# A change to a kernel

A Trainium2 kernel in raw Bass for eight cores. Each change is traced through the code before it is run; then its result is given, and at the end why.

## The inputs

From the reference program:

~~~python
kernel_name = 'mk_metaformer_d1_conv_nhwc384_1a5eb8'
_drawn_inputs = setup_inputs
def setup_inputs(seed: int = 0):
    np.random.seed(seed)
    _w = jnp.asarray
    def _rec_inputs():
        import jax
        import jax.numpy as jnp
        _gk = jax.random.key(seed)
        x = -0.0005963 + 1.001 * jax.random.normal(jax.random.fold_in(_gk, 1), (8, 32, 32, 384), jnp.float32)
        return x
    x = _rec_inputs()
    def _L0_conv_setup():
        import jax, jax.numpy as jnp
        import numpy as np
        B, H, W, DIM = (8, 32, 32, 384)
        HEAD_DIM = 32
        NUM_HEADS = DIM // HEAD_DIM
        ATTN_DIM = NUM_HEADS * HEAD_DIM
        GP_NUM = 20
        key = jax.random.key(seed)
        k1, k2, k3, k4 = jax.random.split(key, 4)
        x = jax.random.normal(k1, (B, H, W, DIM), dtype=jnp.float32)
        W_qkv = jax.random.normal(k2, (DIM, 3 * ATTN_DIM), dtype=jnp.float32) * DIM ** (-0.5)
        gp_w = jax.random.normal(k3, (GP_NUM, DIM), dtype=jnp.float32) * DIM ** (-0.5)
        t_param = jnp.ones((1,), dtype=jnp.float32)
        W_proj = jax.random.normal(k4, (ATTN_DIM, DIM), dtype=jnp.float32) * ATTN_DIM ** (-0.5)
        return {'x': x, 'W_qkv': W_qkv, 'gp_w': gp_w, 't_param': t_param, 'W_proj': W_proj}
    _L0_conv_all = _L0_conv_setup()
    _L0_conv_in = {k: v for k, v in _L0_conv_all.items() if k in ('W_qkv', 'gp_w', 't_param', 'W_proj', )}
    del _L0_conv_all
    def _L0_ffn_setup():
        import jax, jax.numpy as jnp
        import numpy as np
        D_MODEL = 384
        D_FF = 1536
        key = jax.random.key(seed)
        k_x, k1, k2, k3, k4 = jax.random.split(key, 5)
        std = 0.02
        return {'x': jax.random.normal(k_x, (16, 2048, D_MODEL), dtype=jnp.float32), 'c_fc_1': std * jax.random.normal(k1, (1536, 32), dtype=jnp.float32), 'c_fc_2': std * jax.random.normal(k2, (1, 12), dtype=jnp.float32), 'c_proj_1': std * jax.random.normal(k3, (32, 1536), dtype=jnp.float32), 'c_proj_2': std * jax.random.normal(k4, (12, 1), dtype=jnp.float32)}
    _L0_ffn_all = _L0_ffn_setup()
    _L0_ffn_in = {k: v for k, v in _L0_ffn_all.items() if k in ('c_fc_1', 'c_fc_2', 'c_proj_1', 'c_proj_2', )}
    del _L0_ffn_all
    return {
        "x": x,
        "L0_conv_W_qkv": _L0_conv_in["W_qkv"],
        "L0_conv_gp_w": _L0_conv_in["gp_w"],
        "L0_conv_t_param": _L0_conv_in["t_param"],
        "L0_conv_W_proj": _L0_conv_in["W_proj"],
        "L0_ffn_c_fc_1": _L0_ffn_in["c_fc_1"],
        "L0_ffn_c_fc_2": _L0_ffn_in["c_fc_2"],
        "L0_ffn_c_proj_1": _L0_ffn_in["c_proj_1"],
        "L0_ffn_c_proj_2": _L0_ffn_in["c_proj_2"],
    }
def setup_inputs(seed=0):
    import zlib
    import numpy as np
    out = dict(_drawn_inputs(seed))
    spreads = {}
    factors = {'L0_conv_gp_w': 8.0,
     'L0_ffn_c_fc_1': 8.0,
     'L0_ffn_c_fc_2': 8.0,
     'L0_ffn_c_proj_1': 8.0,
     'L0_ffn_c_proj_2': 8.0}
    for name, (base, spread) in spreads.items():
        noise = np.random.default_rng([zlib.crc32(name.encode()), seed]).standard_normal(out[name].shape)
        drawn = base * np.exp(spread * noise) if base else spread * noise
        out[name] = jnp.asarray(drawn.astype(out[name].dtype))
    for name, factor in factors.items():
        out[name] = (out[name] * factor).astype(out[name].dtype)
    return out
~~~

## The kernel

This version passes the check below. Parts that the changes do not touch are left out, as marked.

~~~python
from contextlib import ExitStack
import concourse.bass as bass
from concourse import mybir
F32 = mybir.dt.float32
F32R = mybir.dt.float32r
ALU = mybir.AluOpType
ACT = mybir.ActivationFunctionType
X = mybir.AxisListType.X
P = 128
CORES = 8
TOK, DIM = 1024, 384
HEAD_DIM, GP_NUM, FF = 32, 20, 1536
HEADS = DIM // HEAD_DIM
HG = P // HEAD_DIM
GROUPS = HEADS // HG
KC = DIM // P
TT = TOK // P
CH = 512
NC = TOK // CH
KRON = 32
KIN = DIM // KRON
FB = FF // P
NT = HG * TT
SCALE = float(HEAD_DIM) ** -0.5
SPLIT = 3 * HEAD_DIM
AUG = SPLIT + 2
TILES = HEADS * TT
LAG = 13
AV_LAG = 2
AV_RUN = 2
RING, COPIES, VALUES, G_SLOTS = 6, 3, 4, 2
AV_PARTS = P // HEAD_DIM
AV_W = TOK // AV_PARTS
PIECES = 4
PIECE = TOK // PIECES
S_BANK, ST_BANK, GG_BANK, AV_BANK, SIDE_BANK = 0, 2, 4, 6, 7
CHUNK = 2
CHUNKS = TT // CHUNK
CW = CHUNK * P
TILE_BANKS = (0, 2)
Z_BANK, H_BANKS, P_BANK = 4, (1, 5, 6, 7), 3
PAIRS, HIDDEN = FB // 2, 12
WIDE = DIM + KRON
BY_HAND = 2
DRAIN = TILES - LAG
FILL = LAG - 1
assert FILL % 3 == 0
LOGIT_BANKS = (SIDE_BANK, AV_BANK)
WARM = (12, 4, 6)
QK0 = (("q", 0), ("k", 0), ("k", 1), ("q", 1))
def qk0_count(what, half):
    return QK0.index((what, half)) + 1
def qk0_bank(what, half):
    return 6 * half + (what == "k")
def xt_bank(t):
    return t if t < 6 else t - 4
def over(first, steps, pieces=6):
    return tuple(first + i * steps // pieces for i in range(pieces))
def every_other(first, steps, pieces=6):
    return tuple(first + 2 * (i * steps // pieces) for i in range(pieces))
def scores_first(s):
    return LAG < s <= TILES and s % 2 == 0
SIDE = [
    ("v", 0, 0, over(0, 2)), ("g", 0, 0, (2,)), ("g", 0, 1, (4,)), ("v", 0, 1, over(3, 3)),
    ("q", 1, 0, over(6, 3)), ("lse", 0, 0, (9,)), ("q", 1, 1, over(10, 3)), ("logit", 1, 0, (14,)), ("logit", 1, 1, (16,)),
    ("lse", 1, 0, (17,)), ("k", 1, 0, every_other(18, 2)), ("k", 1, 1, every_other(22, 2)), ("lse", 2, 0, (25,)),
    ("v", 1, 0, every_other(26, 3)), ("g", 1, 0, (32,)), ("lse", 3, 0, (33,)), ("g", 1, 1, (34,)),
    ("v", 1, 1, every_other(36, 3)), ("lse", 4, 0, (41,)), ("q", 2, 0, every_other(42, 2)),
    ("q", 2, 1, every_other(46, 2)), ("lse", 5, 0, (49,)), ("k", 2, 0, every_other(50, 2)),
    ("k", 2, 1, every_other(54, 2)), ("lse", 6, 0, (57,)), ("logit", 2, 0, (58,)), ("logit", 2, 1, (60,)),
    ("v", 2, 0, every_other(62, 2)), ("lse", 7, 0, (65,)), ("g", 2, 0, (66,)), ("g", 2, 1, (68,)),
    ("v", 2, 1, every_other(70, 2)), ("lse", 8, 0, (73,)),
    ("proj", 0, 0, (74, 74)), ("proj", 0, 1, (76, 76)), ("proj", 0, 2, (78, 78)), ("proj", 0, 3, (80, 80)), ("lse", 9, 0, (81,)),
    ("proj", 1, 4, (82, 82, 84, 84)), ("proj", 1, 5, (86, 86, 88, 88)), ("lse", 10, 0, (89,)),
    ("proj", 1, 6, (90, 90, 92, 92)), ("proj", 1, 7, (94, 94, 96, 96)), ("lse", 11, 0, (97,)),
    ("proj", 2, 0, (100, 100)), ("proj", 2, 1, (104, 104)),
]
W_PART_STEPS, FC1_AT = 7, 9
X_PART_AT, X_PART_STEPS = 18, 7
GW_EXP, GW_SUM, GW_NORM = (1, 18, 62), (2, 19, 63), (3, 20, 64)
FILL_TURNS = 6
SPLIT_FROM = {("q", 2): 48, ("k", 2): 52}
TAKE_Z, TAKE_MLP = (4, 9, 15), (8, 14, 20)
FOLDED = TT - CHUNK
PROJECT_AT, BACK_AT = (3, 5, 8), (11, 17, 23)
TURN_AT = {5: (2, 3), 10: (4,), 11: (5,), 16: (6,), 17: (7,)}
OUT_AT = {9: (0, 1, 2), 15: (3, 4, 5), 21: (6, 7, 8)}
STEPS = TILES + LAG + AV_LAG + 2
def s_bank(s):
    return (S_BANK, GG_BANK, ST_BANK)[s % 3] if s < FILL else S_BANK
def s_at(step):
    return [s for s in range(TILES) if (max(s - 2, 0) if s <= FILL else s - 1) == step]
def st_bank(j):
    return ST_BANK if j <= DRAIN else (ST_BANK, GG_BANK, S_BANK)[(j - 1 - DRAIN) % 3]
def gg_bank(j):
    return GG_BANK if j <= DRAIN else (GG_BANK, S_BANK, ST_BANK)[(j - DRAIN) % 3]
def side_turn(what, g, part):
    return [item[:3] for item in SIDE].index((what, g, part))
def shares():
    return [(g, t) for what, g, t, _ in SIDE if what == "proj"]
def share_of(g):
    return ((0,), (0, 1), (1,))[g]
def side_bank(turn):
    return AV_BANK if turn < FILL_TURNS and turn % 2 else SIDE_BANK
def turns_before(turn):
    return sum(side_bank(n) == side_bank(turn) for n in range(turn))
def side_done(what, g, part):
    return SIDE[side_turn(what, g, part)][3][-1] + 1
def split_step(what, g, piece):
    if g == 0:
        return side_done(what, g, piece // 2)
    return max(side_done(what, g, piece // 2) + 1 + piece % 2, SPLIT_FROM.get((what, g), 0) + piece)
def splits_at(step):
    return [(what, g, piece) for what in "qkg" for g in range(GROUPS) for piece in range(PIECES)
            if (g > 0 or what == "g") and split_step(what, g, piece) == step]
def metaformer_layer(nc, x, w_qkv, w_proj, w_proj_last, gp_blocks, t_param, fc1, fc2, p1, p2_blocks, p2, out):
    x_t = x.rearrange("(t p) c -> t p c", p=P)
    out_t = out.rearrange("(t p) c -> t p c", p=P)
    with ExitStack() as ctx:
        def sb(name, shape, dt=F32):
            return ctx.enter_context(nc.sbuf_tensor(name, shape, dt))
        def sem(name):
            return ctx.enter_context(nc.semaphore(name))
# ... lines 124 to 140 left out
        attn_t = sb("attn_t", [P, GROUPS, TOK])
# ... lines 142 to 152 left out
        q_st = sb("q_st", [AUG, HG, TOK], F32R)
        k_st = sb("k_st", [AUG, HG, TOK], F32R)
        ga_st = sb("ga_st", [SPLIT, G_SLOTS, TOK], F32R)
        gb_st = sb("gb_st", [SPLIT, G_SLOTS, TOK], F32R)
        gw = sb("gw", [P, NT, HEAD_DIM])
        gmax, gsum, grec = sb("gmax", [P, NT]), sb("gsum", [P, NT]), sb("grec", [P, NT])
        v_s = sb("v_s", [P, 2, TOK])
        neg_s = sb("neg_s", [P, COPIES, TOK])
        neg_max, row_sum = sb("neg_max", [P, TILES]), sb("row_sum", [P, TILES])
        log_sum, neg_lse = sb("log_sum", [P, TILES]), sb("neg_lse", [P, TILES])
        lse_hi, lse_lo = sb("lse_hi", [TT, P], F32R), sb("lse_lo", [TT, P], F32R)
        attn = sb("attn", [P, RING, TOK])
        csum, crec = sb("csum", [P, TILES]), sb("crec", [P, TILES])
        vc = sb("vc", [P, VALUES, HEAD_DIM])
        o_s = sb("o_s", [P, 2, AV_W])
        attn_flat = attn[:, :, :].rearrange("p r n -> p (r n)")
        xn = attn_flat[:, 0:TT * DIM].rearrange("p (t c) -> p t c", c=DIM)
        fc1_raw = attn_flat[:, TT * DIM:TT * DIM + FF]
        hidden_s = attn_flat[:, 0:HIDDEN * CH].rearrange("p (f n) -> p f n", n=CH)
        w_work = attn_flat[:, 0:3 * TOK]
        w_blocks = w_work[:, 0:KC * DIM].rearrange("p (k j i) -> p k j i", k=KC, i=KIN)
        w_rows = w_work[:, 0:KC * DIM].rearrange("p (a i) -> p a i", i=KIN)
        w_halves = w_work[:, KC * DIM:KC * DIM + 6 * KC * KRON].rearrange("p (a i) -> p a i", i=6)
        w_thirds = w_work[:, KC * DIM + 6 * KC * KRON:KC * DIM + 9 * KC * KRON].rearrange("p (a i) -> p a i", i=3)
        w_pair = w_work[:, KC * DIM + 9 * KC * KRON:KC * DIM + 10 * KC * KRON]
        z4 = g_hi[:, :].rearrange("p (t r j) -> p t r j", r=P // KRON, j=KRON)
        x_work = wqkv[:, 0, :, :, :].rearrange("p w k n -> p (w k n)")
        x_blocks = x_work[:, 0:DIM].rearrange("p (j i) -> p j i", i=KIN)
        x_halves = x_work[:, DIM:DIM + 6 * KRON].rearrange("p (j i) -> p j i", i=6)
        x_thirds = x_work[:, DIM + 6 * KRON:DIM + 9 * KRON].rearrange("p (j i) -> p j i", i=3)
        x_pair = x_work[:, DIM + 9 * KRON:DIM + 10 * KRON]
        part_s = q_src[:, 0:2 * WIDE].rearrange("p (i c) -> p i c", c=WIDE)
        mlp_part = o_s
        spread = kg_src[:, 0:2 * DIM].rearrange("p (i j k) -> p i j k", i=2, k=KIN)
        ps = ctx.enter_context(nc.psum_tensor("ps", [P, 8, CH], F32))
        def wide(bank):
            return ps[:, bank:bank + NC, :].rearrange("p a n -> p (a n)")
        x_loaded = [sem(f"x_loaded{i}") for i in range(TT)]
        qk0_in, qkv_in, v_in, fc1_in = sem("qk0_in"), sem("qkv_in"), sem("v_in"), sem("fc1_in")
        gp_in, weights_in, t_in = sem("gp_in"), sem("weights_in"), sem("t_in")
        last_attn = [sem(f"last_attn{c}") for c in range(AV_PARTS)]
        last_in, centred_ok, x_part_ok, x_part_step = (
            sem("last_in"), sem("centred_ok"), sem("x_part_ok"), sem("x_part_step"))
        first_in, wproj_in, w_part_step, wide_ok = sem("first_in"), sem("wproj_in"), sem("w_part_step"), sem("wide_ok")
        ident_ok, const_ok, ones_ok = sem("ident_ok"), sem("const_ok"), sem("ones_ok")
        t_neg, t_exp, t_act, t_dve, fc1_ok = sem("t_neg"), sem("t_exp"), sem("t_act"), sem("t_dve"), sem("fc1_ok")
        x_stat, x_var_ok, x_rstd_ok, xn_ok, xt_mm, xt_ok = (
            sem("x_stat"), sem("x_var_ok"), sem("x_rstd_ok"), sem("xn_ok"), sem("xt_mm"), sem("xt_ok"))
        qk0_mm, qk0_hi, qk0_lo, q0_whole = sem("qk0_mm"), sem("qk0_hi"), sem("qk0_lo"), sem("q0_whole")
        logit0_mm, logit0_ok = sem("logit0_mm"), sem("logit0_ok")
        side_mm, side_free, alt_free = sem("side_mm"), sem("side_free"), sem("alt_free")
        split_hi, q_split, k_split, g_split = sem("split_hi"), sem("q_split"), sem("k_split"), sem("g_split")
        stacked = [sem(f"stacked{h}") for h in range(HG)]
        g_stacked = [sem(f"g_stacked{h}") for h in range(G_SLOTS)]
        g_exp, g_rec, g_ok = sem("g_exp"), sem("g_rec"), sem("g_ok")
        s_mm, s_max, s_exp, s_log, lse_ok, lse_hi_ok = (
            sem("s_mm"), sem("s_max"), sem("s_exp"), sem("s_log"), sem("lse_ok"), sem("lse_hi_ok"))
        lse_in = [sem(f"lse_in{h}") for h in range(HG)]
        st_mm, st_exp, gg_mm, a_ok = sem("st_mm"), sem("st_exp"), sem("gg_mm"), sem("a_ok")
        c_ok, vc_ok, av_mm, av_ev = sem("c_ok"), sem("vc_ok"), sem("av_mm"), sem("av_ev")
        attn_in = [sem("attn_in0"), sem("attn_in1")]
        part_ok = sem("part_ok")
        pj_mm, y_ok, y_stat, y_var_ok, y_rstd_ok = (
            sem("pj_mm"), sem("y_ok"), sem("y_stat"), sem("y_var_ok"), sem("y_rstd_ok"))
        z_hi_ok, z4_ok, z_mm, z_ok = sem("z_hi_ok"), sem("z4_ok"), sem("z_mm"), sem("z_ok")
        h_mm, h_ok, p_mm, p_ev, e_mm = sem("h_mm"), sem("h_ok"), sem("p_mm"), sem("p_ev"), sem("e_mm")
        out_ok, spread_ok, fold_ok, last_vc_ok = sem("out_ok"), sem("spread_ok"), sem("fold_ok"), sem("last_vc_ok")
        stored = sem("stored")
        dve_step, pool_step = sem("dve_step"), sem("pool_step")
        def wait_turn(engine, what, g, part):
            engine.wait_ge(side_mm, side_turn(what, g, part) + 1)
        def wait_taken(engine, what, g, part):
            turn = side_turn(what, g, part)
            engine.wait_ge(freed(turn), turns_before(turn) + 1)
        def freed(turn):
            return side_free if side_bank(turn) == SIDE_BANK else alt_free
        def stacked_by(hd):
            g, h = divmod(hd, HG)
            return 6 * 16 * (g + 1) - (3 * 16 if h == 0 else 0)
        def turns_at(s):
            return [item[:3] for item in SIDE if item[3][-1] + 1 == s]
        block = ctx.enter_context(nc.Block())
        @block.sync
        def _(sp):
            for t in range(0, TT, 2):
                sp.dma_start(y[:, t, 0:DIM], x_t[t]).then_inc(x_loaded[t], 16)
            sp.wait_ge(const_ok, 2)
            sp.dma_start(k_st[SPLIT:AUG, :, :].bitcast(F32), ones[:, :]).then_inc(ones_ok, 16)
            for t in (TT - 2, TT - 1):
                sp.wait_ge(x_loaded[t], 16)
# ... lines 243 to 246 left out
            sp.dma_start(wqkv[:, 1, :, :, :], w_qkv[:, 1, :, :, :]).then_inc(qkv_in, 16)
            def stack(parts, dst, rows, slot, signal, places=range(3)):
                for r in places:
                    sp.dma_start(dst[HEAD_DIM * r:HEAD_DIM * (r + 1), slot, :].bitcast(F32),
                                 parts[r][rows, :].bitcast(F32)).then_inc(signal, 16)
            def rows_of(hd):
                return slice(HEAD_DIM * (hd % HG), HEAD_DIM * (hd % HG + 1))
            def stack_q(hd, places=range(3)):
                stack((q_hi, q_hi, q_lo), q_st, rows_of(hd), hd % HG, stacked[hd % HG], places)
            def stack_k(hd, places=range(3)):
                stack((k_hi, k_lo, k_hi), k_st, rows_of(hd), hd % HG, stacked[hd % HG], places)
            def restack_q(hd):
                sp.wait_ge(q_split, hd // HG)
                sp.wait_ge(st_mm, TT * (hd - HG + 1))
                stack_q(hd)
            def restack_k(hd):
                sp.wait_ge(k_split, hd // HG)
                stack_k(hd)
            def stack_g(hd):
                sp.wait_ge(g_split, hd // HG + 1)
                if hd >= G_SLOTS:
                    sp.wait_ge(gg_mm, TT * (hd - G_SLOTS + 1))
                stack((g_hi, g_hi, g_lo), ga_st, rows_of(hd), hd % G_SLOTS, g_stacked[hd % G_SLOTS])
                stack((g_hi, g_lo, g_hi), gb_st, rows_of(hd), hd % G_SLOTS, g_stacked[hd % G_SLOTS])
            def load_lse(hd):
                for r, part in enumerate((lse_hi, lse_lo)):
                    if r == 0:
                        sp.wait_ge(lse_hi_ok, hd + 1)
                    else:
                        wait_taken(sp, "lse", hd, 0)
                    sp.dma_start(q_st[SPLIT + r:SPLIT + r + 1, hd % HG, :].bitcast(F32).rearrange("o (t n) -> o t n", n=P),
                                 part[:, :].bitcast(F32)).then_inc(lse_in[hd % HG], 16)
            def load_attn(hd):
                sp.wait_ge(av_ev, hd + 1)
                for c in range(BY_HAND * P // AV_W if hd == HEADS - 1 else 0, AV_PARTS):
                    sp.dma_start(attn_t[rows_of(hd), hd // HG, c * AV_W:(c + 1) * AV_W],
                                 o_s[HEAD_DIM * c:HEAD_DIM * (c + 1), hd % 2, :]).then_inc(last_attn[c] if hd == HEADS - 1 else attn_in[hd % 2], 16)
            def load_last(_):
                sp.wait_ge(wide_ok, 1)
                for c in range(AV_PARTS):
                    sp.dma_start(w_last[HEAD_DIM * c:HEAD_DIM * (c + 1), DIM:WIDE],
                                 wproj[P - HEAD_DIM:P, KC - 1, DIM:WIDE]).then_inc(last_in, 16)
            def stack_first_q(half, signal):
                cols = slice(half * CH, (half + 1) * CH)
                sp.wait_ge(qk0_hi, qk0_count("q", half))
                for r, part in enumerate((q_hi, q_hi, q_lo)):
                    if part is q_lo:
                        sp.wait_ge(qk0_lo, qk0_count("q", half))
                    sp.dma_start(q_st[HEAD_DIM * r:HEAD_DIM * (r + 1), 0, cols].bitcast(F32),
                                 part[rows_of(0), cols].bitcast(F32)).then_inc(signal, 16)
            def stack_both(hd):
                stack_q(hd)
                stack_k(hd)
# ... lines 300 to 326 left out
            def store(a, b):
                sp.dma_start(out_t[a:b].rearrange("t p c -> p t c"), y[:, a:b, 0:DIM]).then_inc(stored, 16)
# ... lines 329 to 336 left out
        def _(pool):
# ... lines 338 to 348 left out
            pool.wait_ge(fold_ok, 1)
            pool.tensor_tensor(fold[:, :], fold_half[:, 0, :], fold_half[:, 1, :], ALU.add).then_inc(fold_ok, 1)
            pool.memset(gw[:, :, :], 0.0).then_inc(const_ok, 1)
            pool.memset(ones[:, :], 1.0).then_inc(const_ok, 1)
            for t in range(TT):
                pool.wait_ge(x_stat, t + 1)
                pool.tensor_tensor(x_var[:, t:t + 1], x_stats_s[:, t, 7:8], eps1[:, :], ALU.add).then_inc(x_var_ok, 1)
                pool.wait_ge(x_var_ok, t + 1)
                pool.tensor_tensor(x_rstd[:, t:t + 1], x_var[:, t:t + 1], minus_half[:, :],
# ... lines 358 to 361 left out
            def rest_of_fc1(r):
                rows_r = slice(KRON * r, KRON * (r + 1))
                pool.tensor_tensor(fc1_s[rows_r, :], attn_flat[rows_r, TT * DIM:TT * DIM + FF],
                                   fc1_s[rows_r, :].bitcast(F32), ALU.subtract).then_inc(fc1_ok, 1)
            splits = [0]
            def split(whole, hi, lo, piece, done):
                cols = slice(piece * PIECE, (piece + 1) * PIECE)
                pool.tensor_copy(hi[:, cols], whole[:, cols]).then_inc(split_hi, 1)
                splits[0] += 1
                pool.wait_ge(split_hi, splits[0])
                last = pool.tensor_tensor(lo[:, cols], whole[:, cols], hi[:, cols].bitcast(F32), ALU.subtract)
                if piece == PIECES - 1:
                    last.then_inc(done, 1)
            def split_piece(what, g, piece):
                if piece % 2 == 0:
                    wait_taken(pool, what, g, piece // 2)
                if piece == 0 and g > 0:
                    if what == "g":
                        for slot in range(G_SLOTS):
                            pool.wait_ge(g_stacked[slot], 6 * 16 * (HG // G_SLOTS) * g)
                    else:
                        for h in range(HG):
# ... lines 384 to 390 left out
            def w_part(n):
# ... lines 392 to 400 left out
                if n == 1:
                    pool.tensor_tensor(w_halves, w_rows[:, :, 0:6], w_rows[:, :, 6:12], ALU.add).then_inc(w_part_step, 1)
                elif n == 2:
                    pool.tensor_tensor(w_thirds, w_halves[:, :, 0:3], w_halves[:, :, 3:6], ALU.add).then_inc(w_part_step, 1)
                elif n == 3:
                    pool.tensor_tensor(w_pair, w_thirds[:, :, 0], w_thirds[:, :, 1], ALU.add).then_inc(w_part_step, 1)
                elif n == 4:
                    pool.tensor_tensor(m, w_pair.rearrange("p (k j) -> p k j", k=KC),
                                       w_thirds[:, :, 2].rearrange("p (k j) -> p k j", k=KC), ALU.add).then_inc(w_part_step, 1)
                elif n == 5:
                    pool.wait_ge(centred_ok, 3)
# ... lines 412 to 416 left out
            def weigh_g(g, these):
                n = these.stop - these.start
                pool.tensor_tensor(gw[:, these, 0:GP_NUM], gw[:, these, 0:GP_NUM],
                                   grec[:, these].unsqueeze(2).broadcast_to([P, n, GP_NUM]), ALU.mult).then_inc(g_ok, 1)
            def x_part(t, n):
                if t == 0 and n == 0:
# ... lines 423 to 432 left out
                elif n == 1:
                    pool.tensor_tensor(x_halves, x_blocks[:, :, 0:6], x_blocks[:, :, 6:12], ALU.add).then_inc(x_part_step, 1)
                elif n == 2:
                    pool.tensor_tensor(x_thirds, x_halves[:, :, 0:3], x_halves[:, :, 3:6], ALU.add).then_inc(x_part_step, 1)
                elif n == 3:
                    pool.tensor_tensor(x_pair, x_thirds[:, :, 0], x_thirds[:, :, 1], ALU.add).then_inc(x_part_step, 1)
                elif n == 4:
                    pool.tensor_tensor(z, x_pair, x_thirds[:, :, 2], ALU.add).then_inc(x_part_step, 1)
                elif n == 5:
                    pool.tensor_tensor(mean_part[:, t:t + 1], x_stats_s[:, t, 6:7], f2_sum[:, :],
# ... lines 443 to 447 left out
            for s in range(STEPS):
# ... lines 449 to 461 left out
                        for part in range(NC):
                            wait_taken(pool, "v", g, part)
                    if j >= VALUES:
                        pool.wait_ge(av_mm, j - VALUES + 1)
                    pool.wait_ge(c_ok, j + 1)
                    first = m * P + h * HEAD_DIM
                    pool.tensor_tensor(vc[:, j % VALUES, :], v_s[:, g % 2, first:first + HEAD_DIM],
                                       crec[:, j:j + 1].broadcast_to([P, HEAD_DIM]), ALU.mult).then_inc(vc_ok, 1)
                if s == 0:
                    pool.wait_ge(g_rec, 1)
                    weigh_g(0, slice(0, NT // 2))
                    pool.wait_ge(g_ok, 1)
                    rest_of_fc1(1)
                    pool.wait_ge(fc1_ok, 2)
                if s == FC1_AT:
                    pool.wait_ge(lse_ok, 1)
                    rest_of_fc1(3)
                    pool.wait_ge(fc1_ok, 3)
                if s in GW_NORM:
                    g = GW_NORM.index(s)
                    pool.wait_ge(g_rec, g + 2)
                    weigh_g(g, slice(NT // 2 if g == 0 else 0, NT))
                if 0 <= s - X_PART_AT < TT * X_PART_STEPS:
                    x_part(*divmod(s - X_PART_AT, X_PART_STEPS))
                for what, g, t in turns_at(s):
                    if what == "proj":
                        wait_taken(pool, what, g, t)
                        pool.wait_ge(x_part_ok, t + 1)
                        if g == GROUPS - 1:
                            pool.wait_ge(part_ok, shares().index((0, t)) + 1)
                        pool.tensor_tensor(y[:, t, :], y[:, t, :], part_s[:, shares().index((g, t)) % 2, :],
                                           ALU.add).then_inc(part_ok, 1)
                for what, g, piece in splits_at(s):
                    split_piece(what, g, piece)
            for t in range(TT):
                pool.wait_ge(y_stat, t + 1)
                pool.tensor_tensor(y_var[:, t:t + 1], y_stats_s[:, t, 7:8], eps2[:, :], ALU.add).then_inc(y_var_ok, 1)
                pool.wait_ge(y_var_ok, t + 1)
                pool.tensor_tensor(y_rstd[:, t:t + 1], y_var[:, t:t + 1], minus_half[:, :], ALU.pow).then_inc(y_rstd_ok, 1)
        @block.scalar
        def _(act):
# ... lines 503 to 510 left out
            def take_x(t):
                act.wait_ge(xt_mm, t + 1)
                act.copy(xn_t[:, :, t * P:(t + 1) * P],
                         ps[:, xt_bank(t), 0:DIM].rearrange("p (k n) -> p k n", k=KC)).then_inc(xt_ok, 1)
            def take_qk0(what, part):
                half = slice(part * CH, (part + 1) * CH)
                act.wait_ge(qk0_mm, qk0_count(what, part))
                if what == "q":
                    act.mul(q_hi[:, half], ps[:, qk0_bank("q", part), :], SCALE).then_inc(qk0_hi, 1)
                else:
                    act.copy(k_hi[:, half], ps[:, qk0_bank("k", part), :]).then_inc(qk0_hi, 1)
            def take_q0_whole(half):
                act.wait_ge(qk0_lo, qk0_count("q", half))
                act.mul(q_src[:, half * CH:(half + 1) * CH], ps[:, qk0_bank("q", half), :], SCALE).then_inc(q0_whole, 1)
            for t in range(TT - 2):
                take_x(t)
# ... lines 527 to 536 left out
            act.wait_ge(qk0_hi, qk0_count("k", 1))
            act.dma_start(k_st[2 * HEAD_DIM:SPLIT, 0, :].bitcast(F32), k_hi[0:HEAD_DIM, :].bitcast(F32)).then_inc(first_in, 16)
            def exp_g(these):
                act.activation(gw[:, these, 0:GP_NUM], gw[:, these, 0:GP_NUM], ACT.Exp, scale=tpar[:, 6:7]).then_inc(g_exp, 1)
            take_qk0("q", 1)
            act.mul(q_src[:, CH:TOK], ps[:, qk0_bank("q", 1), :], SCALE).then_inc(q0_whole, 1)
            act.wait_ge(logit0_ok, 1)
            act.wait_ge(t_dve, 4)
            exp_g(slice(0, NT // 2))
            def side(what, g, part):
# ... lines 547 to 560 left out
                elif what == "v":
                    if part == 0 and g >= 2:
                        act.wait_ge(vc_ok, NT * (g - 1))
                    act.copy(v_s[:, g % 2, half], side_ps).then_inc(done, 1)
                elif what == "g":
# ... lines 566 to 568 left out
                elif what == "proj":
                    n = shares().index((g, part))
                    if n == 0:
                        act.wait_ge(q_split, GROUPS - 1)
                        wait_taken(act, "logit", GROUPS - 1, 1)
                    if n >= 2:
                        act.wait_ge(part_ok, n - 1)
                    act.copy(part_s[:, n % 2, :], side_ps[:, 0:WIDE]).then_inc(done, 1)
            def log_sums(hd):
                cols = slice(TT * hd, TT * (hd + 1))
                act.wait_ge(s_exp, TT * (hd + 1))
                act.activation(log_sum[:, cols], row_sum[:, cols], ACT.Ln).then_inc(s_log, 1)
            def exp_products(j):
                act.wait_ge(st_mm, j + 1)
                if j == 0:
                    act.wait_ge(wide_ok, 1)
                    act.wait_ge(xt_mm, TT)
                if j == 3:
                    act.wait_ge(fc1_ok, 3)
                if j >= RING:
                    act.wait_ge(av_mm, j - RING + 1)
                act.activation(attn[:, j % RING, :], wide(st_bank(j)), ACT.Exp).then_inc(st_exp, 1)
            for s in range(STEPS):
                for turn in turns_at(s):
# ... lines 593 to 619 left out
            def take_z(c):
                act.wait_ge(z_mm, CHUNK * (c + 1))
                act.copy(z_s[:, c, :], ps[:, Z_BANK, 0:CW]).then_inc(z_ok, 1)
            def gelu(q):
                act.wait_ge(h_mm, q + 1)
                if q >= HIDDEN:
                    act.wait_ge(p_mm, (q - HIDDEN) // 2 + 1)
                act.activation(hidden_s[:, q % HIDDEN, :], ps[:, H_BANKS[q % len(H_BANKS)], :], ACT.Gelu).then_inc(h_ok, 1)
            def take_mlp(c):
                act.wait_ge(p_mm, (c + 1) * KC)
                if c == 1:
                    for part in range(BY_HAND * P // AV_W, AV_PARTS):
                        act.wait_ge(last_attn[part], 16)
                if c >= 2:
                    act.wait_ge(e_mm, CHUNK * (c - 1))
                act.copy(mlp_part[:, c % 2, :], ps[:, P_BANK, 0:CW]).then_inc(p_ev, 1)
# ... lines 636 to 644 left out
        def _(pe):
            pe.wait_ge(ident_ok, 1)
            def transpose_x(t):
                pe.wait_ge(xn_ok, t + 1)
                if xt_bank(t) != t:
                    pe.wait_ge(xt_ok, xt_bank(t) + 1)
                for k in range(KC):
                    mm = pe.transpose(ps[:, xt_bank(t), k * P:(k + 1) * P], xn[:, t, k * P:(k + 1) * P], ident[:, :])
                mm.then_inc(xt_mm, 1)
            def qk0(what, first):
                if what == "q" and first == 0:
                    pe.wait_ge(qk0_in, 16)
                pe.wait_ge(xt_ok, first + 2)
                tok, at = slice(first * P, (first + 2) * P), first * P % CH
                for k in range(KC):
                    mm = pe.matmul(ps[:, qk0_bank(what, first * P // CH), at:at + 2 * P], wqkv[:, 0, "qk".index(what), k, :],
                                   xn_t[:, k, tok], start=(k == 0), stop=(k == KC - 1))
                if at + 2 * P == CH:
                    mm.then_inc(qk0_mm, 1)
            def keep_awake(n):
                for _ in range(n):
                    pe.matmul(ps[:, TT - 1, 0:P], ident[:, :], ident[:, :], start=True, stop=True)
# ... lines 667 to 679 left out
            qk0("k", 6)
            def logits(g, part, bank):
                w = HG * GP_NUM
                for i in range(4):
                    t = 4 * part + i
                    mm = pe.matmul(ps[:, bank, i * w:(i + 1) * w], q_src[:, t * P:(t + 1) * P], gpb[:, g, :],
                                   start=True, stop=True)
                return mm
# ... lines 688 to 693 left out
            def side(turn, what, g, part, piece, pieces):
# ... lines 695 to 722 left out
                elif what == "g":
                    if part == 0:
                        pe.wait_ge(g_ok, g + 1 if g == 0 else g + 2)
                    elif g == 0:
                        pe.wait_ge(g_ok, 2)
                    for i in range(4):
                        t = 4 * part + i
                        mm = pe.transpose(side_ps[:, i * P:(i + 1) * P],
                                          gw[:, HG * t:HG * (t + 1), :].rearrange("p h m -> p (h m)"), ident[:, :])
                elif what == "proj":
                    if piece == 0:
                        pe.wait_ge(weights_in, 16 * 4)
                        for n in range(2):
                            pe.wait_ge(attn_in[n], 16 * AV_PARTS * HG // 2 * (share_of(g)[-1] + 1))
                        pe.wait_ge(wide_ok, 1)
                    i, n = divmod(piece, len(share_of(g)))
                    k, cols = share_of(g)[n], slice(WIDE // 2 * i, WIDE // 2 * (i + 1))
                    mm = pe.matmul(side_ps[:, cols], attn_t[:, k, part * P:(part + 1) * P], wproj[:, k, cols],
                                   start=(n == 0), stop=(k == share_of(g)[-1]))
                else:
                    pe.wait_ge(lse_ok, g + 1)
                    mm = pe.transpose(side_ps[0:TT, 0:P], neg_lse[:, TT * g:TT * (g + 1)], ident[:, :])
                if piece == pieces - 1:
                    mm.then_inc(side_mm, 1)
            def scores(s):
                hd, t = divmod(s, TT)
                g, h = divmod(hd, HG)
                if s == 0:
                    pe.wait_ge(first_in, 6 * 16)
                elif t == 0 or s == TT // NC:
                    pe.wait_ge(stacked[h], stacked_by(hd))
                if s > FILL:
                    pe.wait_ge(s_max, s)
                elif s >= 3:
                    pe.wait_ge(s_max, s - 2)
                for c in range(NC):
                    mm = pe.matmul(ps[:, s_bank(s) + c, :], q_st[0:SPLIT, h, t * P:(t + 1) * P],
                                   k_st[0:SPLIT, h, c * CH:(c + 1) * CH], start=True, stop=True)
                mm.then_inc(s_mm, 1)
            def transposed(j):
                hd, m = divmod(j, TT)
                g, h = divmod(hd, HG)
                if j == 0:
                    pe.wait_ge(ones_ok, 16)
                    pe.wait_ge(s_max, FILL)
                if m == 0:
                    pe.wait_ge(lse_in[h], 32 * (g + 1))
                if j > DRAIN + 1:
                    pe.wait_ge(a_ok, j - 1)
                elif j >= 1:
                    pe.wait_ge(st_exp, j)
                for c in range(NC):
                    mm = pe.matmul(ps[:, st_bank(j) + c, :], k_st[:, h, m * P:(m + 1) * P], q_st[:, h, c * CH:(c + 1) * CH],
                                   start=True, stop=True)
                mm.then_inc(st_mm, 1)
            def group_weights(j):
                hd, m = divmod(j, TT)
                slot = hd % G_SLOTS
                if m == 0:
                    pe.wait_ge(g_stacked[slot], 6 * 16 * (hd // G_SLOTS + 1))
                if j == 0:
                    pe.wait_ge(s_max, FILL)
                elif j <= DRAIN:
                    pe.wait_ge(a_ok, j)
                elif j == DRAIN + 1:
                    pe.wait_ge(s_max, TILES)
                else:
                    pe.wait_ge(st_exp, j)
                for c in range(NC):
                    mm = pe.matmul(ps[:, gg_bank(j) + c, :], ga_st[:, slot, m * P:(m + 1) * P],
                                   gb_st[:, slot, c * CH:(c + 1) * CH], start=True, stop=True)
                mm.then_inc(gg_mm, 1)
            def project_early(t):
                rows = slice(0, P - HEAD_DIM)
                if t == 0:
                    for n in range(2):
                        pe.wait_ge(attn_in[n], 16 * AV_PARTS * (HEADS // 2 - n))
                    pe.wait_ge(st_exp, TILES)
                else:
                    pe.wait_ge(a_ok, TILES - 1)
                pe.matmul(ps[:, TILE_BANKS[t], 0:WIDE], attn_t[rows, KC - 1, t * P:(t + 1) * P], wproj[rows, KC - 1, :],
                          start=True, stop=False)
            def weigh_values(j):
                hd, m = divmod(j, TT)
                if j >= TILES - BY_HAND:
                    project_early(j - TILES + BY_HAND)
                if j == 0:
                    pe.wait_ge(alt_free, FILL_TURNS // 2)
                elif m == 0:
                    pe.wait_ge(av_ev, hd)
# ... lines 813 to 816 left out
                for c in range(AV_PARTS):
                    mm = pe.matmul(ps[HEAD_DIM * c:HEAD_DIM * (c + 1), AV_BANK, 0:AV_W], vc[:, j % VALUES, :],
                                   attn[:, j % RING, c * AV_W:(c + 1) * AV_W], start=(m == 0), stop=(m == TT - 1))
                mm.then_inc(av_mm, 1)
            for s in range(STEPS):
                j = s - LAG
# ... lines 823 to 832 left out
                if s == 0:
                    pe.wait_ge(q0_whole, NC)
                    logits(0, 1, LOGIT_BANKS[1]).then_inc(logit0_mm, 1)
                if j % AV_RUN == 0 and AV_RUN <= j <= TILES:
# ... lines 837 to 842 left out
            def project(t):
                if t >= len(TILE_BANKS):
                    pe.wait_ge(y_ok, t - len(TILE_BANKS) + 1)
                here, tok = ps[:, TILE_BANKS[t % len(TILE_BANKS)], 0:WIDE], slice(t * P, (t + 1) * P)
                alone = (1, t) in shares()
                if not alone:
                    pe.matmul(here, attn_t[:, 1, tok], wproj[:, 1, :], start=True, stop=False)
                pe.wait_ge(last_attn[t * P // AV_W], 16)
                pe.matmul(here, attn_t[:, KC - 1, tok], wproj[:, KC - 1, :], start=alone, stop=True).then_inc(pj_mm, 1)
            def project_last(t):
                if t == 0:
                    pe.wait_ge(av_ev, HEADS)
                    pe.wait_ge(last_in, 16 * AV_PARTS)
                c, i = divmod(t * P, AV_W)
                rows = slice(HEAD_DIM * c, HEAD_DIM * (c + 1))
                pe.matmul(ps[:, TILE_BANKS[t % len(TILE_BANKS)], 0:WIDE], o_s[rows, (HEADS - 1) % 2, i:i + P], w_last[rows, :],
                          start=False, stop=True).then_inc(pj_mm, 1)
            def turn(t):
                pe.wait_ge(z4_ok, t + 1)
                c, i = divmod(t, CHUNK)
                if i == 0 and c > 0:
                    pe.wait_ge(z_ok, c)
                pe.transpose(ps[:, Z_BANK, i * P:(i + 1) * P], z4[:, t, :, :].rearrange("p r j -> p (r j)").bitcast(F32),
                             ident[:, :]).then_inc(z_mm, 1)
            def hidden_pair(q):
                c, n = divmod(q, PAIRS)
                if n == 0:
                    pe.wait_ge(z_ok, c + 1)
                if q >= len(H_BANKS):
                    pe.wait_ge(h_ok, q - len(H_BANKS) + 1)
                for i in range(2):
                    f = 2 * n + i
                    mm = pe.matmul(ps[:, H_BANKS[q % len(H_BANKS)], i * CW:(i + 1) * CW], fc1_s[:, f * P:(f + 1) * P],
                                   z_s[:, c, :], start=True, stop=True)
                mm.then_inc(h_mm, 1)
            def mlp_out(r):
                c, n = divmod(r, KC)
                pe.wait_ge(h_ok, 2 * r + 2)
                if n == 0 and c > 0:
                    pe.wait_ge(p_ev, c)
                for i in range(4):
                    pair, half = 2 * r + i // 2, i % 2
                    mm = pe.matmul(ps[KRON * i:KRON * (i + 1), P_BANK, 0:CW], p1_s[:, 4 * n + i, :],
                                   hidden_s[:, pair % HIDDEN, half * CW:(half + 1) * CW], start=(n == 0), stop=(n == KC - 1))
                mm.then_inc(p_mm, 1)
            def back_to_tokens(c):
                pe.wait_ge(p_ev, c + 1)
                for i in range(CHUNK):
# ... lines 891 to 894 left out
                    else:
                        pe.wait_ge(spread_ok, t - len(TILE_BANKS) + 1)
                    here, part = ps[:, TILE_BANKS[t % len(TILE_BANKS)], :], mlp_part[:, c % 2, i * P:(i + 1) * P]
                    if t < FOLDED:
                        pe.matmul(here[:, 0:KRON], part, fold[:, :], start=True, stop=True).then_inc(e_mm, 1)
                    else:
                        pe.matmul(here[:, 0:DIM], part, p2_s[:, :], start=True, stop=True).then_inc(e_mm, 1)
            def stay_awake(n):
                for _ in range(n):
                    pe.matmul(ps[:, H_BANKS[1], :], fc1_s[:, 0:P], fc1_s[:, 0:CH], start=True, stop=True)
# ... lines 905 to 929 left out
        def _(dve):
            steps = [0]
            def mark(ins):
                steps[0] += 1
                ins.then_inc(dve_step, 1)
            def settle():
                dve.wait_ge(dve_step, steps[0])
            def step(ins):
                mark(ins)
                settle()
            def norm_x(t):
                dve.wait_ge(x_rstd_ok, t + 1)
                dve.tensor_scalar(xn[:, t, :], y[:, t, 0:DIM], x_stats_s[:, t, 6:7], x_rstd[:, t:t + 1],
                                  ALU.subtract, ALU.mult).then_inc(xn_ok, 1)
# ... lines 944 to 952 left out
            dve.wait_ge(t_in, 16)
            dve.tensor_scalar(tpar[:, 7:8], tpar[:, 0:1], -1.0, None, ALU.mult).then_inc(t_neg, 1)
            dve.wait_ge(t_neg, 1)
            dve.tensor_tensor(tpar[:, 1:2], tpar[:, 0:1], tpar[:, 7:8], ALU.min).then_inc(t_dve, 1)
            def rest_of_qk0(n):
                what, part = QK0[n]
                half, side_ps = slice(part * CH, (part + 1) * CH), ps[:, qk0_bank(what, part), :]
                dve.wait_ge(qk0_hi, n + 1)
                if what == "q":
                    dve.scalar_tensor_tensor(q_lo[:, half], side_ps, SCALE, q_hi[:, half].bitcast(F32),
                                             ALU.mult, ALU.subtract).then_inc(qk0_lo, 1)
                else:
                    dve.tensor_tensor(k_lo[:, half], side_ps, k_hi[:, half].bitcast(F32),
                                      ALU.subtract).then_inc(qk0_lo, 1)
            def sum_g(these):
                step(dve.tensor_reduce(gsum[:, these], gw[:, these, 0:GP_NUM], X, ALU.add))
                dve.reciprocal(grec[:, these], gsum[:, these]).then_inc(g_rec, 1)
            def take_logits(part, bank, taken):
                w = NT // 2
                these = slice(w * part, w * (part + 1))
                logits = ps[:, bank, 0:w * GP_NUM].rearrange("p (a m) -> p a m", m=GP_NUM)
                step(dve.tensor_reduce(gmax[:, these], logits, X, ALU.max))
                dve.tensor_tensor(gw[:, these, 0:GP_NUM], logits,
                                  gmax[:, these].unsqueeze(2).broadcast_to([P, w, GP_NUM]),
                                  ALU.subtract).then_inc(taken, 1)
            def take_logits0(part):
                dve.wait_ge(logit0_mm, part + 1)
                take_logits(part, LOGIT_BANKS[part], logit0_ok)
            for n in range(len(QK0) - 1):
                rest_of_qk0(n)
            dve.wait_ge(t_act, 1)
            dve.scalar_tensor_tensor(tpar[:, 4:5], tpar[:, 0:1], 0.0, tpar[:, 3:4], ALU.max, ALU.add).then_inc(t_dve, 1)
            dve.wait_ge(t_dve, 2)
            dve.tensor_scalar(tpar[:, 5:6], tpar[:, 4:5], SCALE, None, ALU.mult).then_inc(t_dve, 1)
            dve.wait_ge(t_dve, 3)
            dve.reciprocal(tpar[:, 6:7], tpar[:, 5:6]).then_inc(t_dve, 1)
            dve.wait_ge(wproj_in, 16 * 2)
            dve.tensor_reduce(f2_sum[:, :], f2_s[:, :], X, ALU.add).then_inc(centred_ok, 1)
            dve.wait_ge(centred_ok, 1)
            dve.tensor_scalar(f2_mean[:, :], f2_sum[:, :], 1.0 / DIM, None, ALU.mult).then_inc(centred_ok, 1)
            dve.tensor_reduce(w_sum[:, :], wproj[:, :, 0:DIM], X, ALU.add).then_inc(centred_ok, 1)
            dve.wait_ge(const_ok, 1)
            take_logits0(0)
            dve.wait_ge(q0_whole, NC)
            dve.tensor_tensor(q_lo[:, CH:TOK], q_src[:, CH:TOK], q_hi[:, CH:TOK].bitcast(F32),
                              ALU.subtract).then_inc(qk0_lo, 1)
            def side(what, g, part):
# ... lines 1000 to 1004 left out
                elif (what, g, part) == ("g", 0, 1):
                    wait_turn(dve, what, g, part)
                    dve.tensor_copy(kg_src[:, part * CH:(part + 1) * CH], side_ps).then_inc(done, 1)
                elif what == "lse":
                    wait_turn(dve, what, g, part)
# ... lines 1010 to 1015 left out
            for s in range(STEPS):
                j = s - LAG
                if s < TILES:
                    dve.wait_ge(s_mm, s + 1)
                    if s >= COPIES:
                        dve.wait_ge(s_exp, s - COPIES + 1)
                    dve.tensor_scalar(neg_s[:, s % COPIES, :], wide(s_bank(s)), -1.0, 3.4e38, ALU.mult, ALU.min,
                                      accum_out=neg_max[:, s:s + 1]).then_inc(s_max, 1)
                if s == 0:
                    dve.wait_ge(g_exp, 1)
                    sum_g(slice(0, NT // 2))
                elif s == 1:
                    take_logits0(1)
                for turn in turns_at(s):
                    side(*turn)
                if 0 <= j < TILES:
                    a = attn[:, j % RING, :]
                    dve.wait_ge(st_exp, j + 1)
                    dve.wait_ge(gg_mm, j + 1)
                    dve.tensor_tensor_reduce(a, wide(gg_bank(j)), a, 1.0, 1e-8, ALU.mult, ALU.add,
                                             csum[:, j:j + 1]).then_inc(a_ok, 1)
                if j == TILES - 1:
                    dve.wait_ge(a_ok, TILES)
                    dve.wait_ge(av_mm, TILES - VALUES)
                    first = (TT - 1) * P + (HG - 1) * HEAD_DIM
                    step(dve.reciprocal(crec[:, j:j + 1], csum[:, j:j + 1]))
                    dve.tensor_scalar(vc[:, j % VALUES, :], v_s[:, (GROUPS - 1) % 2, first:first + HEAD_DIM],
                                      crec[:, j:j + 1], None, ALU.mult).then_inc(last_vc_ok, 1)
                if s in GW_SUM:
                    g = GW_SUM.index(s)
                    dve.wait_ge(g_exp, g + 2)
                    sum_g(slice(NT // 2 if g == 0 else 0, NT))
            def z_hi(t):
                dve.wait_ge(y_rstd_ok, t + 1)
                dve.tensor_scalar(z4[:, t, 0:2, :], y[:, t, DIM:WIDE].unsqueeze(1).broadcast_to([P, 2, KRON]),
                                  y_rstd[:, t:t + 1], None, ALU.mult).then_inc(z_hi_ok, 1)
            def z_lo(t):
                dve.wait_ge(z_hi_ok, t + 1)
                dve.scalar_tensor_tensor(z4[:, t, 2:4, :], y[:, t, DIM:WIDE].unsqueeze(1).broadcast_to([P, 2, KRON]),
                                         y_rstd[:, t:t + 1], z4[:, t, 0:2, :].bitcast(F32),
                                         ALU.mult, ALU.subtract).then_inc(z4_ok, 1)
            dve.wait_ge(part_ok, len(shares()))
            for t in range(TT):
                dve.wait_ge(pj_mm, t + 1)
                dve.tensor_tensor(y[:, t, :], ps[:, TILE_BANKS[t % len(TILE_BANKS)], 0:WIDE], y[:, t, :],
                                  ALU.add).then_inc(y_ok, 1)
                dve.wait_ge(y_ok, t + 1)
                mark(dve.bn_stats(y_stats_s[:, t, 0:6], y[:, t, 0:DIM]))
                if t >= 1:
                    z_hi(t - 1)
# ... lines 1066 to 1072 left out
            for c in range(FOLDED // CHUNK):
# ... lines 1074 to 1081 left out
                for t in tiles:
                    dve.wait_ge(spread_ok, t + 1)
                    dve.tensor_tensor(y[:, t, 0:DIM], spread[:, t % 2, :, :].rearrange("p j k -> p (j k)"), y[:, t, 0:DIM],
                                      ALU.add).then_inc(out_ok, 1)
            for t in range(FOLDED, TT):
                dve.wait_ge(e_mm, t + 1)
                dve.tensor_tensor(y[:, t, 0:DIM], ps[:, TILE_BANKS[t % len(TILE_BANKS)], 0:DIM], y[:, t, 0:DIM],
                                  ALU.add).then_inc(out_ok, 1)
def kernel(x, L0_conv_W_qkv, L0_conv_gp_w, L0_conv_t_param, L0_conv_W_proj,
           L0_ffn_c_fc_1, L0_ffn_c_fc_2, L0_ffn_c_proj_1, L0_ffn_c_proj_2):
    import numpy as np
    import concourse.bacc as bacc
    from concourse.bass_utils import run_bass_kernel_spmd
    def rows(w):
        w = np.asarray(w)
        return np.ascontiguousarray(w.reshape(-1, P, w.shape[1]).transpose(1, 0, 2))
# ... lines 1098 to 1104 left out
    arrays = {
# ... lines 1106 to 1108 left out
        "w_proj_last": np.ascontiguousarray(np.tile(np.asarray(L0_conv_W_proj)[DIM - HEAD_DIM:], (AV_PARTS, 1))),
        "gp_blocks": blocks.reshape(P, GROUPS, HG * GP_NUM),
        "t_param": np.ascontiguousarray(np.broadcast_to(np.asarray(L0_conv_t_param).reshape(1, 1), (P, 1))),
        "fc1": np.ascontiguousarray(np.tile(np.asarray(L0_ffn_c_fc_1).T, (4, 1))),
# ... lines 1113 to 1120 left out
    args = [nc.dram_tensor(name, a.shape, mybir.dt.from_np(a.dtype), kind="ExternalInput").ap()
            for name, a in in_maps[0].items()]
    args.append(nc.dram_tensor("out", (TOK, DIM), F32, kind="ExternalOutput").ap())
# ... lines 1124 to 1127 left out
~~~

## The check

Each version is built for the chip and then run in the instruction-level simulator with its race detector on. The run must end, and the outputs must be finite and agree with the reference within bounds. A version can fail by a data race, a semaphore race, a deadlock, NaN or inf, wrong values, a read of memory that it has not written, or a refusal by the build. The simulator fills memory that was never written with NaN and refuses most reads of bytes that still belong to an earlier tile.

## Change 1, to the kernel above

~~~diff
--- before.py
+++ after.py
@@ -23,6 +23,7 @@
 NT = HG * TT
 SCALE = float(HEAD_DIM) ** -0.5
 SPLIT = 3 * HEAD_DIM
+HALF = P // 2
 AUG = SPLIT + 2
 TILES = HEADS * TT
 LAG = 13
@@ -744,6 +745,14 @@
                     mm = pe.transpose(side_ps[0:TT, 0:P], neg_lse[:, TT * g:TT * (g + 1)], ident[:, :])
                 if piece == pieces - 1:
                     mm.then_inc(side_mm, 1)
+            def two_rows(bank, weights, moving, rows):
+                for first in (True, False):
+                    a, b = (0, 1) if first else (1, 0)
+                    pe.matmul(ps[:, bank + a, :], weights[0:HALF, :], moving[0:HALF, a * CH:(a + 1) * CH],
+                              start=first, stop=not first)
+                    mm = pe.matmul(ps[:, bank + b, :], weights[HALF:rows, :], moving[HALF:rows, b * CH:(b + 1) * CH],
+                                   start=first, stop=not first)
+                return mm
             def scores(s):
                 hd, t = divmod(s, TT)
                 g, h = divmod(hd, HG)
@@ -755,10 +764,7 @@
                     pe.wait_ge(s_max, s)
                 elif s >= 3:
                     pe.wait_ge(s_max, s - 2)
-                for c in range(NC):
-                    mm = pe.matmul(ps[:, s_bank(s) + c, :], q_st[0:SPLIT, h, t * P:(t + 1) * P],
-                                   k_st[0:SPLIT, h, c * CH:(c + 1) * CH], start=True, stop=True)
-                mm.then_inc(s_mm, 1)
+                two_rows(s_bank(s), q_st[:, h, t * P:(t + 1) * P], k_st[:, h, :], SPLIT).then_inc(s_mm, 1)
             def transposed(j):
                 hd, m = divmod(j, TT)
                 g, h = divmod(hd, HG)
@@ -771,10 +777,7 @@
                     pe.wait_ge(a_ok, j - 1)
                 elif j >= 1:
                     pe.wait_ge(st_exp, j)
-                for c in range(NC):
-                    mm = pe.matmul(ps[:, st_bank(j) + c, :], k_st[:, h, m * P:(m + 1) * P], q_st[:, h, c * CH:(c + 1) * CH],
-                                   start=True, stop=True)
-                mm.then_inc(st_mm, 1)
+                two_rows(st_bank(j), k_st[:, h, m * P:(m + 1) * P], q_st[:, h, :], AUG).then_inc(st_mm, 1)
             def group_weights(j):
                 hd, m = divmod(j, TT)
                 slot = hd % G_SLOTS
@@ -788,10 +791,7 @@
                     pe.wait_ge(s_max, TILES)
                 else:
                     pe.wait_ge(st_exp, j)
-                for c in range(NC):
-                    mm = pe.matmul(ps[:, gg_bank(j) + c, :], ga_st[:, slot, m * P:(m + 1) * P],
-                                   gb_st[:, slot, c * CH:(c + 1) * CH], start=True, stop=True)
-                mm.then_inc(gg_mm, 1)
+                two_rows(gg_bank(j), ga_st[:, slot, m * P:(m + 1) * P], gb_st[:, slot, :], SPLIT).then_inc(gg_mm, 1)
             def project_early(t):
                 rows = slice(0, P - HEAD_DIM)
                 if t == 0:
~~~

### Trace

1. Hunks in order.
   - Constant `HALF = P // 2` = 64.
   - New helper `two_rows(bank, weights, moving, rows)`: four matmuls over PSUM banks `bank` and `bank + 1`, contraction rows 0:64 and 64:`rows`. It returns the last matmul.
   - `scores`: two K=96 matmuls become `two_rows(s_bank(s), q_st, k_st, SPLIT)`; increments `s_mm`.
   - `transposed`: two K=98 matmuls become `two_rows(st_bank(j), k_st, q_st, AUG)`; increments `st_mm`.
   - `group_weights`: two K=96 matmuls become `two_rows(gg_bank(j), ga_st, gb_st, SPLIT)`; increments `gg_mm`.

2. The helper by hand, with `bank` = 0 and `rows` = 96.
   - `first` True gives a=0, b=1. M1: rows 0:64, moving columns 0:512, bank 0, start=True, stop=False. M2: rows 64:96, moving columns 512:1024, bank 1, start=True, stop=False.
   - `first` False gives a=1, b=0. M3: rows 0:64, columns 512:1024, bank 1, start=False, stop=True. M4: rows 64:96, columns 0:512, bank 0, start=False, stop=True.
   - Bank 0 receives M1 + M4, columns 0:512 over all 96 rows. Bank 1 receives M2 + M3, columns 512:1024 over all 96 rows. If the writes are taken one after another, the sums are those of the old code.

3. Does a `start=True` erase another group's written state? M1 clears only bank 0 and M2 only bank 1, since the zero region is one 2 KiB bank times the quadrants written. M=128 covers all four quadrants in every write. Each bank has one open group. M3 then finds bank 1's bits set by M2, and M4 finds bank 0's set by M1. This closes.

4. Shapes and slices.
   - `q_st[:, h, t*P:(t+1)*P]` is an AP of 98 by 128; `weights[0:HALF, :]` is 64 by 128 and `weights[HALF:rows, :]` is 32 by 128, or 34 by 128 with `AUG` = 98. `moving[..., a*CH:(a+1)*CH]` has 512 columns, one bank of fp32.
   - `ga_st` and `gb_st` have 96 partitions, so 64:96 is in range.
   - Starts 0 and 64 are legal row positions (0/32/64/96), and both operands of each matmul start on the same partition.
   - The output is still PSUM fp32, 128 partitions, from F32R operands. Nothing out of bounds.

5. Are new bytes read before being written? `scores` reads rows 0:96 of `q_st` and `k_st`, as before. `transposed` reads rows 0:98; its `ones_ok` wait at j=0 and its `lse_in[h]` wait at m=0 stand before the first matmul. `group_weights` keeps `g_stacked[slot]`. All waits precede `two_rows` on the PE queue, so no source lost its guard.

6. Does one increment cover four matmuls? `s_mm`, `st_mm` and `gg_mm` still count one per call: s=0 gives 1, s=50 gives 51, s=95 gives 96. The increment is on M4. The Trainium skill's TensorE page says matmuls are monotone in program order in start and end, even when packed in row tiles, so an increment on the last issued is sound. Readers such as `dve.wait_ge(s_mm, s + 1)` therefore find M1 to M3 finished too. No cross-engine race comes from this, and no wait count changed, so no cycle of waits is added.

7. Banks against other engines. `scores(0)` uses banks 0,1, `scores(1)` 4,5, `scores(2)` 2,3. From s=12, which is `FILL`, `s_bank` is 0. `transposed` uses 2,3 and `group_weights` 4,5 in the middle. In the tail, `st_bank(j)` and `gg_bank(j)` rotate over the same pairs. Each function keeps its own waits on `s_max`, `st_exp` or `a_ok` ahead of its first write. The set of banks is unchanged, so PE against VectorE or ScalarE is guarded as before.

8. PE against PE inside one call. Before the change, each matmul had K=96 or K=98 from partition 0. That needs all four 32-row groups' mode, so consecutive matmuls belong to one row tile. Now the operands start at partition 0 with K=64, or at partition 64 with K=32 or 34. The row position follows the operand's start partition, so M1 and M3 sit in the row tile at 0 and M2 and M4 in the one at 64. Do writes from different row tiles meet in one bank?
   - M1 (tile 0) writes bank 0 and M2 (tile 64) writes bank 1. Both may run together, about 4 ns apart, in different banks. That pair is harmless, and the a/b alternation provides it.
   - M3 (tile 0) writes bank 1. It follows M1 in its own row tile; nothing holds it for M2. M2 started after M1 and streams the same 512 columns, so M2 can still be writing bank 1 when M3 begins. Same bank, same four quadrants, different row tiles.
   - M4 (tile 64) writes bank 0, which M1 (tile 0) wrote. M4 follows M2 in its row tile, with no wait on M1; the increment attached to M4 comes after it.

9. Does queue order close step 8? Monotone start and end does not exclude overlap: M3 may start before M2 ends. The PSUM page of the Trainium skill says different row tiles cannot access one bank at the same time, that the ISA does not restrict it, and that software must synchronise. It reports a collision error for two TensorE writes from different row tiles of one tiling mode into one bank × quadrant. In `transposed` both parts, K=64 and K=34, need a 64-row tile, so it is that one-mode case. For `scores` and `group_weights`, with K=32 at 64, the second tile can be a 32-row one; how mixed modes are sequenced the skill does not say.

10. Is there any wait between the four matmuls? The body of `two_rows` has two `pe.matmul` calls in a loop, with no `pe.wait_ge` and no `then_inc` on M1 or M2. So M2 and M3 on `bank + 1` are unordered beyond the queue. For `scores(0)` this is banks 0 and 1; for `transposed(0)` banks 2 and 3; for a tail j the rotated pair. It repeats in all 96 calls of each function.

11. Neighbouring PE work. The previous bank user is separated by `s_max`, `st_exp` or `a_ok` waits on results of complete matmuls, so the boundary between calls on one pair is fenced. Parts of `weigh_values` and of the PE loop are left out; the finding does not need them, as the conflict lies inside one helper call.

12. Weighing. Arithmetic, zero regions, counts, bounds and source guards close. The remaining fault is the unsynchronised pair of row-tile writes into one PSUM bank, M2 with M3 and M4 after M1, met first in `scores(0)` or, in the clear one-mode form, in `transposed(0)`. If only queue order counted, values would be right and the version would pass; the rule on row tiles says queue order is not enough. The forecast is a PSUM bank conflict reported as a data race.

Verdict before the run: it fails with a data race (chance of passing: 30 in 100).

### Result

The version failed with a data race.

~~~text
PsumBankConflict: PSUM bank conflict (core 0): PE WRITE(ps) and the earlier PE WRITE(ps) both use PSUM bank 3, partitions 0-31, and nothing orders them: the earlier instruction is PE instruction #175 and engine PE is only synchronized with PE instructions through #165. PSUM collision: two Tensor Engine matmuls from different row tiles (stationary operands at SBUF partitions 64 and 0, tiling mode 64x128) write the same PSUM bank quadrant (partitions 0-127 and 0-127) without ordering. The PE array runs different row tiles of one tiling mode concurrently; on trn2 this is NRT error 1004 (PSUM_COLLISION) at 4 or more fp32 columns per matmul and silently wrong sums at 1-2 columns.
Prior Instruction I-2242 :  PE Matmult out=[dt.float32@ps_set+1536:[[4096, 128], [1, 512]]] in=[dt.float32r@q_st_set+262656:[[4096, 34], [1, 512]], dt.float32r@k_st_set+262144:[[4096, 34], [1, 128]]] start_tensor_calc=True stop_tensor_calc=False tile_size=(64, 128) tile_position=(64, 0) 
Current Instruction I-2243 :  PE Matmult out=[dt.float32@ps_set+1536:[[4096, 128], [1, 512]]] in=[dt.float32r@q_st_set+512:[[4096, 64], [1, 512]], dt.float32r@k_st_set:[[4096, 64], [1, 128]]] start_tensor_calc=False stop_tensor_calc=True tile_size=(64, 128) tile_position=(0, 0) 
~~~

## Trying a fix

Steps 8 to 10 found it. I-2242 is M2 of `transposed` (34 rows from partition 64), I-2243 its M3 (64 rows from 0); both write bank 3. M2 is PE #175, known only through #165. A completion wait before M3 is needed, placed in `two_rows` for all callers.

~~~diff
--- before.py
+++ after.py
@@ -220,5 +220,5 @@
         out_ok, spread_ok, fold_ok, last_vc_ok = sem("out_ok"), sem("spread_ok"), sem("fold_ok"), sem("last_vc_ok")
         stored = sem("stored")
-        dve_step, pool_step = sem("dve_step"), sem("pool_step")
+        dve_step, pool_step, row_step = sem("dve_step"), sem("pool_step"), sem("row_step")
         def wait_turn(engine, what, g, part):
             engine.wait_ge(side_mm, side_turn(what, g, part) + 1)
@@ -746,4 +746,5 @@
                 if piece == pieces - 1:
                     mm.then_inc(side_mm, 1)
+            row_steps = [0]
             def two_rows(bank, weights, moving, rows):
                 for first in (True, False):
@@ -753,4 +754,8 @@
                     mm = pe.matmul(ps[:, bank + b, :], weights[HALF:rows, :], moving[HALF:rows, b * CH:(b + 1) * CH],
                                    start=first, stop=not first)
+                    if first:
+                        row_steps[0] += 1
+                        mm.then_inc(row_step, 1)
+                        pe.wait_ge(row_step, row_steps[0])
                 return mm
             def scores(s):
~~~

M2's increment comes at completion, and matmuls complete in order, so the wait covers M1 as well: M3 may follow M2 on `bank + 1`, and M4 may follow M1 on `bank`. M1 with M2, and M3 with M4, still use separate banks. The count reaches 288, one per call, each awaited before the next, so no cycle appears. The remaining risk is a fault in the tail or a left-out part that the first message hid. Chance of passing: 88 in 100.

The patched version passed the check.

The pass confirms that the wait on `row_step`, which holds M3 for M2 and M4 for M1, is the missing order, with all sums intact; the patched version was not run on a chip. The patch cures the fault and keeps the row split and both pairs, M1 with M2 and M3 with M4. It gives up overlap between the pairs. No run shows that `scores` and `group_weights` need the wait too.

## Why change 1 failed

The deciding rule is in the message and in the Trainium skill's PSUM page: two row tiles of one mode must not write one bank × quadrant unordered. Before the change each bank got one matmul of 96 or 98 rows from partition 0, so these functions had no second row tile. By the PSUM page the fault exists on the chip too. This kernel on a chip: not run.

The trace in hindsight. The forecast was right. Step 8 decided it, with the M2 and M3 pair on `bank + 1`; step 9 found the one-mode form in `transposed`.

Step 11 is false in "separated by `s_max`, `st_exp` or `a_ok` waits": `scores(0)` waits on `first_in`, and `scores(1)` and `scores(2)` on none of these; their earlier bank users lie partly in left-out lines. Step 7 makes the same slip in "Each function keeps its own waits on `s_max`, `st_exp` or `a_ok` ahead of its first write": the first write of `scores` is behind `first_in` alone.

The result settles step 12's open choice: the first report is in `transposed`, not `scores(0)`. The doubt in step 9 about mixed modes stays open for the failing version on a chip; in the patched version the wait in `two_rows` orders M2 before M3 and M1 before M4 in all three functions, whatever the modes.

To carry over. When matmuls take their rows from partition ranges that start at different row positions, as in a split contraction, check each pair from different row tiles of one tiling mode. If both write one PSUM bank × quadrant, accumulating or not, the later one needs a real wait for the earlier one to complete, or an explicit drain; matmul queue order does not suffice.
